# A change to a kernel

A Trainium2 kernel in raw Bass. Each change is traced through the code before it is run; then its result is given, and at the end why.

## The inputs

The reference program's inputs, by name, type and shape:

~~~text
x: float32 [64, 32, 512]
ctx_1024: float32 [64, 257, 512]
mask_Bx1x1xS2_fk0: float32 [64, 1, 1, 257]
L0_xattn_Wq: float32 [512, 512]
L0_xattn_bq: float32 [512]
L0_xattn_Wk: float32 [512, 512]
L0_xattn_bk: float32 [512]
L0_xattn_Wv: float32 [512, 512]
L0_xattn_bv: float32 [512]
L0_xattn_Wo: float32 [512, 512]
L0_xattn_bo: float32 [512]
L0_attn_in_proj_w: float32 [512, 2048]
L0_attn_conv_w: float32 [1024, 1, 4]
L0_attn_conv_b: float32 [1024]
L0_attn_x_proj_w: float32 [1024, 33]
L0_attn_dt_w: float32 [1024]
L0_attn_dt_b: float32 [1024]
L0_attn_A_log: float32 [1024, 16]
L0_attn_D: float32 [1024]
L0_attn_out_proj_w: float32 [1024, 512]
L0_ffn_w1: float32 [2048, 512]
L0_ffn_b1: float32 [2048]
L0_ffn_w2: float32 [512, 2048]
L0_ffn_b2: float32 [512]
~~~

## The kernel

This version passes the check below. Parts that the changes do not touch are left out, as marked.

~~~python
from contextlib import ExitStack
import concourse.bass as bass
import numpy as np
from concourse import mybir
P = 128
ALU = mybir.AluOpType
ACT = mybir.ActivationFunctionType
AX = mybir.AxisListType
F32 = mybir.dt.float32
BF16 = mybir.dt.bfloat16
B, S, D = 64, 32, 512
KEYS = 257
H, DEPTH = 16, 32
DI, NS, TAPS = 1024, 16, 4
FF = 2048
DC, IC, FC = D // P, DI // P, FF // P
# ... lines 17 to 27 left out
def wait(engine, semaphore, value):
    if isinstance(value, int) and value <= 0:
        return
    engine.wait_ge(semaphore, value)
def perceiver_kernel(nc, x, ctx_kv, mask, Wq, bq, Wk, bk, Wv, bv, Wo, bo, Win, conv_w, conv_b, Wx,
# ... lines 33 to 42 left out
    with ExitStack() as ctx:
        def sem(name):
            return ctx.enter_context(nc.semaphore(name))
        bank = [ctx.enter_context(nc.psum_tensor(f"bank{i}", [P, 512], F32)) for i in range(8)]
        def keep(name, shape, dt=F32):
            return ctx.enter_context(nc.sbuf_tensor(name, shape, dt))
        idf = keep("idf", [P, P])
# ... lines 50 to 62 left out
        win_sb = sb("win_sb", [P, DC, 2 * DI])
        wx_sb = sb("wx_sb", [P, IC, 2 * NS + 1])
        wout_sb = sb("wout_sb", [P, IC, D])
# ... lines 66 to 72 left out
        xn2T = sb("xn2T", [P, DC, P])
# ... lines 74 to 76 left out
        zs = sb("zs", [P, IC, P])
# ... lines 78 to 84 left out
        xD = sb("xD", [P, IC, P])
        stats = sb("stats", [P, 3, 12])
        ln_out = sb("ln_out", [P, D])
# ... lines 88 to 131 left out
        xblk = sd("xblk", [P, DC, TB])
        hq = sd("hq", [P, 2, FC, P], BF16)
# ... lines 134 to 139 stand in the diff
        w2q = h_sb[:, 0:2, :].rearrange("p a b -> p (a b)").bitcast(BF16).rearrange("p (j f) -> p j f", f=FF)
        tail = w1qT[:, :, :].rearrange("p a b -> p (a b)").bitcast(F32).rearrange("p (n d) -> p n d", d=D)
# ... lines 142 to 175 left out
        k_copied = sem("k_copied")
# ... lines 177 to 180 left out
        scored = sem("scored")
# ... lines 182 to 201 left out
        xn2T_copied = sem("xn2T_copied")
        in_psum = sem("in_psum")
        xpad_ready = sem("xpad_ready")
# ... lines 205 to 212 left out
        dtrow_psum = sem("dtrow_psum")
        dtrow_copied = sem("dtrow_copied")
# ... lines 215 to 219 left out
        scan_step = sem("scan_step")
# ... lines 221 to 228 left out
        tail_kept = sem("tail_kept")
        tail_gated = sem("tail_gated")
        y_ready = sem("y_ready")
        out_psum = sem("out_psum")
        x2_ready = sem("x2_ready")
# ... lines 234 to 269 left out
        CHAIN = [(0, 0), (0, 1), (0, 2)]
        for c in range(1, IC):
# ... lines 272 to 347 stand in the diff
                    part.out_rows(PREV)
# ... lines 349 to 356 stand in the diff
                    part.ffn_prefetch()
            part.gate(LAST, IC - 1)
            part.out_part(LAST, IC - 1)
# ... lines 360 to 366 left out
        def schedule(part, engine):
# ... lines 368 to 386 left out
            def interval(ta, tm, to, more):
                here, front, back = ta is not None, tm is not None, to is not None
                for b in range(BT):
                    following = here and (b < BT - 1 or more)
                    g = ta * BT + b if here else None
                    keys = DC * (g + 2) if following else 0
# ... lines 393 to 401 left out
                    if b == 0 and front:
                        part.x1_write(tm)
                        part.mamba_norm(tm)
# ... lines 405 to 407 left out
                    if here:
                        part.scores(g, ta, b, to)
                    if following:
                        part.kv_transpose(g + 1, ta + 2 if b == BT - 1 else 0)
                        if not isinstance(g, int) or g + 2 < B:
# ... lines 413 to 419 stand in the diff
                    if b == 2 and here and more:
                        part.ln_q_rstd(ta + 1)
                    if b == 3 and back:
                        part.out_rstd(to)
                    if b > 0:
                        place("a")
                    if here:
                        part.softmax(g)
# ... lines 428 to 434 stand in the diff
                        part.ln_q_rows(ta + 1)
                    if b == 3 and here and more:
                        part.q_product(ta + 1)
# ... lines 438 to 443 stand in the diff
                        part.keys_copy(g + 1, 0)
# ... lines 445 to 459 stand in the diff
                        part.mamba_in(tm, keys)
# ... lines 461 to 467 stand in the diff
                    place("b")
                    if b > 0 and here:
                        part.transpose_p(g)
                    if b == 0 and front:
# ... lines 472 to 509 stand in the diff
                        part.values_copy(g + 1, 1)
# ... lines 511 to 519 stand in the diff
                    if b == 3 and front:
                        part.mamba_keep(tm)
                    if b == 3 and back:
                        part.out_transpose(to, keys)
                    if b == 3 and here:
                        part.wo_product(ta, keys)
# ... lines 526 to 532 left out
        class Part:
# ... lines 534 to 555 left out
            def scores(self, g, t, b, to): pass
# ... lines 557 to 559 left out
            def weigh_values(self, g, t, b): pass
            def wo_product(self, t, keys): pass
# ... lines 562 to 567 stand in the diff
            def mamba_taps(self, t, q): pass
            def mamba_conv(self, t): pass
            def mamba_silu(self, t): pass
            def mamba_gate(self, t, keys): pass
            def gate_silu(self, t): pass
            def mamba_bcd(self, t, keys): pass
            def rows_load(self, t, i): pass
            def mamba_keep(self, t): pass
            def dt_row(self, t, keys): pass
# ... lines 577 to 580 left out
            def mamba_skip(self, t): pass
            def decays(self, t, halves): pass
            def scans(self, t, steps): pass
            def mamba_gated(self, t): pass
            def kept_sum(self, t): pass
# ... lines 586 to 591 stand in the diff
            def feed(self, t, c):
                self.multiply(t, c)
                self.scan(t, c)
# ... lines 595 to 598 left out
            def out_rows(self, t): pass
            def out_max(self, t): pass
# ... lines 601 to 606 stand in the diff
            return bank[2 + n % 3][:, 0:256].bitcast(BF16).rearrange("p (k q) -> p k q", k=4)
        def wT_out(n):
# ... lines 609 to 626 left out
        def apart(engine):
            engine.sem_inc(passed, 1)
        BQKV_DMAS, EARLY_DMAS, OTHER_DMAS = 9, 2, 9
        @block.sync
        def _(sp):
            sp.dma_start(idf[:], ident_f).then_inc(ident_loaded, 16)
            sp.dma_start(ln_out[0:B, :], ctx_kv[:, KEYS - 1, :]).then_inc(last_rows, 16)
            class Loads(Part):
# ... lines 635 to 660 left out
                def load_x(self, t):
# ... lines 662 to 664 left out
                    if isinstance(t, int) and t == 0:
# ... lines 666 to 668 left out
                def mamba_bcd(self, t, keys):
                    for i in range(2):
                        wait(sp, bc_loaded[i], 16 * t)
# ... lines 672 to 677 stand in the diff
                            sp.wait_ge(tail_fed, item(PREV, IC - 1))
                        else:
                            sp.wait_ge(tail_weighed, 2 * item(PREV, IC - 1) + 2)
                    elif not (isinstance(t, int) and t == 0):
                        sp.wait_ge(scan_step, 4 * IC * (t - 1) + DONE[IC - 1, 2 * i])
                    apart(sp)
                    sp.dma_start(BC[:, NS * i:NS * (i + 1), :], bcd_dram[NS * i:NS * (i + 1)].partition_broadcast(P)
                                 ).then_inc(bc_loaded[i], 16)
                def out_sum(self, t):
                    sp.wait_ge(x2_ready, t + 1)
                    apart(sp)
# ... lines 689 to 730 left out
            def rest_of_setup():
# ... lines 732 to 743 left out
                sp.dma_start(wout_sb[:], Wout.rearrange("(c p) n -> p c n", p=P)).then_inc(w_loaded, 16)
                sp.dma_start(win_sb[:], Win.rearrange("(c p) n -> p c n", p=P)).then_inc(w_loaded, 16)
# ... lines 746 to 766 left out
        def _(pe):
# ... lines 768 to 774 left out
            class Products(Part):
# ... lines 776 to 778 left out
                def kv_transpose(self, g, rows):
                    pe.wait_ge(ctx_loaded, 16 * (g + 1))
                    for i in range(2):
                        if i == 0:
                            wait(pe, v_copied, 2 * g - 1 if not isinstance(g, int) or g else 0)
                            wait(pe, xnT_copied, 1 if isinstance(g, int) and g == 1 else rows)
# ... lines 785 to 791 left out
                def last_values(self):
                    pe.wait_ge(scored, DC)
# ... lines 794 to 798 left out
                def kv_keys(self, g, b, ta, tm, to, more):
                    if isinstance(g, int) and g == 0:
                        pe.wait_ge(wk_grouped, DC)
                        pe.wait_ge(lastT_copied, 1)
                    wait(pe, k_copied, DC * g)
                    for j in range(2):
                        if b == 0 and j == 0 and to is not None:
                            wait(pe, xn3T_copied, to)
                        if b == 0 and j == 1:
                            wait(pe, x1_ready, ta)
                        if b == 1 and tm is not None:
                            pe.wait_ge(xpad_ready, 2 * tm + j + 1)
                        if b == 2 and j == 0 and tm is not None:
                            pe.wait_ge(bcd_copied, tm + 1)
                        if b == 2 and j == 1 and tm is not None:
                            pe.wait_ge(dtrow_copied, tm + 1)
                        if b == 3 and tm is not None:
                            pe.wait_ge(zs_ready, 2 * tm + j + 1)
                        if b == 3 and j == 1 and more:
                            pe.wait_ge(q_ready, ta + 2)
                        for m in (2 * j, 2 * j + 1):
# ... lines 820 to 826 left out
                def kv_values(self, g, h):
                    if isinstance(g, int) and g == 0:
# ... lines 829 to 834 left out
                def scores(self, g, t, b, to):
                    if b == 0:
                        pe.wait_ge(q_ready, t + 1)
                    pe.wait_ge(k_copied, DC * (g + 1))
                    if isinstance(g, int) and g == 0:
                        pe.wait_ge(kcol_ready, 1)
                    if isinstance(g, int) and g == 1:
                        pe.wait_ge(last_vT_ready, 1)
                    if isinstance(g, int) and g == 3:
                        pe.wait_ge(bias_ready, 1)
                    wait(pe, o_copied, HC * g)
                    if b == 3 and to is not None:
                        pe.wait_ge(x2_ready, to + 1)
                    apart(pe)
                    for j in range(HC):
                        for m in range(DC):
# ... lines 851 to 855 left out
                def transpose_p(self, g):
                    for h in range(2):
                        for m in range(DC):
                            pe.wait_ge(p_ready, DC * g + m + 1)
                            last = pe.transpose(bank[2 + h][:, m * P:(m + 1) * P], Pr[:, m, h * P:(h + 1) * P], idf[:])
# ... lines 861 to 876 left out
                def wo_product(self, t, keys):
                    pe.wait_ge(o_copied, HC * BT * (t + 1))
                    wait(pe, k_copied, keys)
# ... lines 880 to 882 left out
                def q_transpose(self, t):
                    pe.wait_ge(ln_done[0], t + 1)
                    pe.wait_ge(v_copied, 1 if isinstance(t, int) and t == 0 else 2 * BT * t - 1)
                    for c in range(DC):
                        last = pe.transpose(bank[0][:, c * P:(c + 1) * P], ln_out[:, c * P:(c + 1) * P], idf[:])
                    last.then_inc(xnT_psum, 1)
                def q_product(self, t):
                    if isinstance(t, int) and t == 0:
                        pe.wait_ge(k_copied, DC)
                        pe.wait_ge(wq_scaled, DC + 1)
                    if not (isinstance(t, int) and t < 2):
                        pe.wait_ge(zs_ready, 2 * (t - 1))
                    pe.wait_ge(xnT_copied, t + 1)
                    for m in range(DC):
                        for c in range(DC):
# ... lines 898 to 912 stand in the diff
                        for c in range(DC):
                            n = (4 * q + e) * P
                            last = pe.matmul(bank[6 + q % 2][:, e * P:(e + 1) * P], win_sb[:, c, n:n + P],
# ... lines 916 to 921 stand in the diff
                    wait(pe, x1_ready, t + 1)
                    self.in_product(1)
                def mamba_gate(self, t, keys):
                    wait(pe, k_copied, keys - DC // 2)
                    pe.wait_ge(bcd_copied, t + 1)
                    self.in_product(2)
                    wait(pe, k_copied, keys)
                    pe.wait_ge(xpad_ready, 2 * (t + 1))
                    pe.wait_ge(dtrow_copied, t + 1)
                    self.in_product(3)
                def mamba_bcd(self, t, keys):
                    pe.wait_ge(xs_ready, t + 1)
                    wait(pe, k_copied, keys)
                    pe.wait_ge(xpad_ready, 2 * (t + 1))
# ... lines 936 to 939 left out
                def dt_row(self, t, keys):
                    pe.wait_ge(bcd_copied, t + 1)
                    wait(pe, k_copied, keys - DC if not isinstance(keys, int) or keys else 0)
                    pe.matmul(bank[7][:, 0:P], idf[0:2 * NS + 1, 2 * NS:2 * NS + 1].broadcast_to([2 * NS + 1, P]), bcd[:],
                              start=True, stop=True).then_inc(dtrow_psum, 1)
                def mamba_out(self, t):
                    pe.wait_ge(y_ready, t + 1)
                    for c in range(IC):
                        last = pe.matmul(bank[5][:], zs[:, c, :], wout_sb[:, c, :], start=(c == 0), stop=(c == IC - 1))
                    last.then_inc(out_psum, 1)
                def weights_transpose(self, pieces):
                    for n in pieces:
# ... lines 952 to 956 left out
                        for k in range(4):
                            src = (w1q[:, n, k * P:(k + 1) * P] if n < FC
# ... lines 959 to 965 stand in the diff
                        if n % (NS // 2) == 0:
                            pe.wait_ge(tail_weighed, 2 * i + 1 + n // (NS // 2))
                        pe.matmul(bank[i % 2][:, 0:P], idf[:], state(i)[:, n, :], start=(n == 0), stop=False)
                    pe.wait_ge(xsD_ready, t + 1)
                    pe.matmul(bank[i % 2][:, 0:P], idf[:], xD[:, c, :], start=False, stop=True).then_inc(tail_summed, 1)
                def out_part(self, t, c):
# ... lines 972 to 978 stand in the diff
                    pe.wait_ge(ln_done[2], t + 1)
                    wait(pe, k_copied, keys)
                    pe.wait_ge(zs_ready, 2 * NT if isinstance(t, int) and t == NT - 1 else 2 * (t + 2))
                    for c in range(DC):
                        last = pe.transpose(bank[6][:, c * P:(c + 1) * P], ln_out[:, c * P:(c + 1) * P], idf[:])
# ... lines 984 to 1020 left out
        def _(act):
            act.wait_ge(setup_pool, 2)
            class Functions(Part):
                def weights_transpose(self, pieces):
                    act.wait_ge(x1_ready, NT)
                    for n in pieces:
                        act.wait_ge(wT_psum, n + 1)
                        act.copy(wT_out(n), wT_in(n)).then_inc(wT_copied, 1)
# ... lines 1029 to 1038 left out
                def group_keys(self):
                    act.wait_ge(wk_loaded, 16)
                    for c in range(DC):
                        act.copy(grouped(wk_sb, c), ungrouped(0, c)).then_inc(wk_grouped, 1)
                def keys_copy(self, g, j):
# ... lines 1044 to 1047 left out
                    for m in (2 * j, 2 * j + 1):
                        act.activation(KT[:, m, 0:KF], bank[6 + j][:, (m % 2) * KF:(m % 2 + 1) * KF],
                                       ACT.Identity, bias=bqkv[:, 1, m:m + 1]).then_inc(k_copied, 1)
                def values_copy(self, g, h):
                    wait(act, o_psum, g)
                    act.wait_ge(v_psum, 2 * g + h + 1)
                    act.copy(V[:, h, :], bank[h][:]).then_inc(v_copied, 1)
# ... lines 1055 to 1057 left out
                def q_transpose(self, t):
                    act.wait_ge(xnT_psum, t + 1)
                    wait(act, q_psum, t)
                    act.copy(xnT[:].rearrange("p c q -> p (c q)"), bank[0][:]).then_inc(xnT_copied, 1)
                def softmax(self, g):
                    for m in range(DC):
                        act.wait_ge(scored, DC * g + m + 1)
# ... lines 1065 to 1073 left out
                def mamba_rows(self, t):
                    if isinstance(t, int) and t == 0:
                        act.wait_ge(bias_stored, 16)
                    wait(act, xnT_psum, tiles(t + 2))
                    wait(act, xn3T_psum, t - 1)
                    self.layernorm_rows(1, t, x1[:])
# ... lines 1080 to 1095 left out
                def weigh_values(self, g, t, b):
# ... lines 1097 to 1099 left out
                    for j in range(HC):
                        rows = slice(j * DEPTH, (j + 1) * DEPTH)
                        act.copy(oT[rows, :, b * S:(b + 1) * S],
                                 bank[4][rows, :].rearrange("p (m q) -> p m q", m=DC)[:, :, j * S:(j + 1) * S]
                                 ).then_inc(o_copied, 1)
                def transpose_p(self, g):
                    act.wait_ge(pt_psum, 2 * g + 1)
                    act.copy(PT[:, 0].rearrange("p m q -> p (m q)"), bank[2][:]).then_inc(pt_copied, 1)
                    act.wait_ge(pt_psum, 2 * g + 2)
                    act.copy(PT[:, 1].rearrange("p m q -> p (m q)"), bank[3][:]).then_inc(pt1_copied, 1)
                def mamba_transpose(self, t, keys):
                    if isinstance(t, int) and t == 0:
# ... lines 1112 to 1118 stand in the diff
                    act.wait_ge(in_psum, 4 * t + q + 1)
                    act.copy(xpad[:, 16 * q:16 * (q + 1), TAPS - 1:],
                             bank[6 + q][:].rearrange("p (e s) -> p e s", s=S)).then_inc(xpad_ready, 1)
                def mamba_taps(self, t, q):
                    if q == 0:
                        if isinstance(t, int) and t == 0:
# ... lines 1125 to 1127 left out
                    act.wait_ge(xpad_ready, 2 * t + q + 1)
# ... lines 1129 to 1133 left out
                def mamba_silu(self, t):
                    act.wait_ge(conv_done, (TAPS - 1) * IC * (t + 1))
                    act.activation(xs[:], xs[:], ACT.Silu).then_inc(xs_ready, 1)
                    act.preload_act_table_set("natural_log_exp_and_others")
                def mamba_bcd(self, t, keys):
# ... lines 1139 to 1141 left out
                    act.copy(bcd[:], bank[6][0:2 * NS + 1, 0:P]).then_inc(bcd_copied, 1)
                def dt_row(self, t, keys):
                    act.wait_ge(dtrow_psum, t + 1)
# ... lines 1145 to 1154 stand in the diff
                    act.wait_ge(dt_step, 10 * t + 8)
                    act.activation(soft_tmp, dt[:], ACT.Abs).then_inc(dt_act, 1)
# ... lines 1157 to 1161 left out
                def mamba_skip(self, t):
                    wait(act, y_ready, t)
                    act.wait_ge(xs_ready, t + 1)
                    for c in range(IC):
                        last = act.mul(xD[:, c, :], xs[:, c, :], chan[:, 3, c:c + 1])
                    last.then_inc(xsD_ready, 1)
                def decays(self, t, halves):
                    first = isinstance(t, int) and t == 0
# ... lines 1170 to 1176 stand in the diff
                            elif not first:
                                act.wait_ge(scan_step, 4 * IC * (t - 1) + DONE[IC - 2 + c, 1])
                        for n in range(NS // 2 * half, NS // 2 * (half + 1)):
                            last = act.activation(
                                dA[:, c % 2, n * BT:(n + 1) * BT, 1:],
                                dt[:, c, :].rearrange("p (b s) -> p b s", s=S)[:, :, 1:],
                                ACT.Exp, scale=A_sb[:, c, n:n + 1])
                        if half == 1:
                            last.then_inc(dA_ready, 1)
                def out_transpose(self, t, keys):
                    act.wait_ge(xn3T_psum, t + 1)
                    if not (isinstance(t, int) and t == 0):
                        act.wait_ge(xn3_stored, 16 * t)
                    act.copy(xn3T[:].rearrange("p c q -> p (c q)"), bank[6][:]).then_inc(xn3T_copied, 1)
            schedule(Functions(), act)
            act.wait_ge(x2_ready, NT)
# ... lines 1193 to 1209 left out
            act.copy(brow, bank[5][:]).then_inc(rows_copied, 1)
            act.copy(srow, bank[4][:]).then_inc(rows_copied, 1)
# ... lines 1212 to 1215 left out
        def _(pool):
# ... lines 1217 to 1219 left out
            def rstd(i, t):
# ... lines 1221 to 1223 left out
                pool.tensor_scalar(stats[:, i, 8:9], stats[:, i, 7:8], LN_EPS, None, ALU.add).then_inc(ln_rstd[i], 1)
# ... lines 1225 to 1230 left out
            class Side(Part):
                def kv_keys(self, g, b, ta, tm, to, more):
                    wait(pool, scored, DC * g)
                    pool.wait_ge(mask_loaded, 16 * (g + 1))
                    apart(pool)
                    pool.tensor_scalar(maskn[:], maskb[:], -NEG, 1.0, ALU.mult, ALU.mult).then_inc(mask_scaled, 1)
                def ln_q_rstd(self, t):
                    rstd(0, t)
                def residual(self, t):
# ... lines 1240 to 1243 left out
                    else:
                        pool.wait_ge(bias_loaded, 16 * BT * (t + 1))
                        apart(pool)
                        pool.tensor_tensor(xbo[:], x_sb[:], bo_sb[:], ALU.add).then_inc(xbo_ready, 1)
                def mamba_norm(self, t):
                    rstd(1, t)
                def scans(self, t, steps):
                    for k in steps:
                        c, op = CHAIN[k]
                        if op == 2 and not whole(c):
                            pool.wait_ge(scan_step, 4 * IC * t + k + 1)
# ... lines 1255 to 1285 left out
        def _(dve):
# ... lines 1287 to 1303 left out
            class Elementwise(Part):
# ... lines 1305 to 1377 left out
                def x1_write(self, t):
# ... lines 1379 to 1387 left out
                    else:
                        dve.tensor_tensor(x1[:], bank[7][:], xbo[:], ALU.add).then_inc(x1_ready, 1)
                def bias_table(self):
                    dve.wait_ge(bias_psum, 1)
                    dve.wait_ge(early_loaded, 16 * EARLY_DMAS)
                    dve.tensor_tensor(bias_rows, bank[5][0:B, :], bo_sb[0:B, :], ALU.add).then_inc(bias_ready, 1)
# ... lines 1394 to 1399 left out
                def mamba_conv(self, t):
                    dve.wait_ge(xpad_zeroed, t + 1)
                    for half in range(2):
                        for k in range(1, TAPS):
                            for c in range(4 * half, 4 * half + 4):
                                acc = xs[:, c, :].rearrange("p (b s) -> p b s", s=S)
                                src = xpad[:, c * BT:(c + 1) * BT, TAPS - 1 - k:TAPS - 1 - k + S]
                                tap = convw[:, c, TAPS - 1 - k:TAPS - k]
                                if k == 1:
                                    dve.wait_ge(tap_done, IC * t + c + 1)
                                else:
                                    dve.wait_ge(conv_done, (TAPS - 1) * (IC * t + 4 * half) + 4 * (k - 2) + c % 4 + 1)
                                dve.scalar_tensor_tensor(acc, src, tap, acc, ALU.mult, ALU.add).then_inc(conv_done, 1)
                def mamba_steps(self, t):
                    dve.wait_ge(dtrow_copied, t + 1)
                    wait(dve, dA_ready, IC * t)
                    for c in range(IC):
                        dve.tensor_scalar(dt[:, c, :], BC[:, 2 * NS, :], chan[:, 1, c:c + 1], chan[:, 2, c:c + 1],
                                          ALU.mult, ALU.add).then_inc(dt_step, 1)
                def mamba_dt(self, t):
                    for i, half in enumerate((slice(0, IC // 2), slice(IC // 2, IC))):
                        dve.wait_ge(dt_act, 4 * t + 3 + i)
                        dve.scalar_tensor_tensor(dt[:, half, :], dt[:, half, :], 0.0, soft_tmp[:, half, :],
                                                 ALU.max, ALU.add).then_inc(dt_step, 1)
                def mamba_u(self, t):
                    if isinstance(t, int) and t == LAST:
                        dve.wait_ge(tail_kept, 2)
                        dve.wait_ge(tail_fed, item(PREV, IC - 1))
                    else:
                        wait(dve, y_ready, t)
                    for i, half in enumerate((slice(0, IC // 2), slice(IC // 2, IC))):
                        dve.wait_ge(dt_step, 10 * t + 9 + i)
                        dve.wait_ge(xs_ready, t + 1)
                        dve.tensor_tensor(u[:, half, :], dt[:, half, :], xs[:, half, :], ALU.mult).then_inc(u_ready, 1)
                def last_sum(self, t, c):
                    tile = hb[:, c % 2]
                    dve.wait_ge(scan_step, 4 * IC * t + DONE[c, 2])
                    if not whole(c):
                        dve.wait_ge(hb_added[c % 2], 16 * ((IC // 2 - c % 2) * t + c // 2 + 1))
                    n = NS // 2 if whole(c) else NS // 4
                    done = (2 * IC + 1) * t + 2 * c
                    while n > 1:
                        dve.tensor_tensor(tile[:, 0:n, :], tile[:, 0:n, :], tile[:, n:2 * n, :], ALU.add
                                          ).then_inc(sum_step, 1)
                        done += 1
                        dve.wait_ge(sum_step, done)
                        n //= 2
                    return dve.tensor_tensor(u[:, c, :], tile[:, 0, :], tile[:, 1, :], ALU.add)
                def scans(self, t, steps):
                    for k in steps:
# ... lines 1450 to 1452 left out
                        if op == 0:
# ... lines 1454 to 1458 left out
                            if c >= 2:
                                dve.wait_ge(scan_step, 4 * IC * t + DONE[c - 2, 3])
                            elif not (isinstance(t, int) and t == 0):
                                dve.wait_ge(scan_step, 4 * IC * (t - 1) + DONE[IC - 2 + c, 3])
                            ins = dve.tensor_tensor(tile, u[:, c, :].unsqueeze(1).broadcast_to([P, NS, P]),
                                                    BC[:, 0:NS, :], ALU.mult)
                        elif op == 1:
                            dve.wait_ge(scan_step, 4 * IC * t + DONE[c, 0])
                            dve.wait_ge(dA_ready, IC * t + c + 1)
                            ins = dve.tensor_tensor_scan(flat, dA[:, c % 2].rearrange("p n s -> p (n s)"), flat, 0.0,
                                                         ALU.mult, ALU.add)
                        elif op == 2:
                            dve.wait_ge(scan_step, 4 * IC * t + DONE[c, 1])
                            if c == 0:
                                dve.wait_ge(bc_loaded[1], 16 * (t + 1))
                            ins = dve.tensor_tensor(tile, tile, BC[:, NS:2 * NS, :], ALU.mult)
                        else:
# ... lines 1476 to 1489 stand in the diff
                def scan(self, t, c):
                    i = item(t, c)
                    flat = state(i).rearrange("p n q -> p (n q)")
                    dve.wait_ge(tail_fed, i)
                    dve.wait_ge(dA_ready, IC * t + c + 1)
                    dve.tensor_tensor_scan(flat, dA[:, c % 2].rearrange("p n s -> p (n s)"), flat, 0.0,
                                           ALU.mult, ALU.add).then_inc(tail_scanned, 1)
                def weigh(self, t, c):
                    i = item(t, c)
                    if i == 0:
                        dve.wait_ge(scan_step, 4 * IC * t + DONE[c, 1])
                    else:
                        dve.wait_ge(tail_scanned, i)
                    if c == 0:
                        dve.wait_ge(bc_loaded[1], 16 * (t + 1))
                    for n in range(2):
                        half = slice(NS // 2 * n, NS // 2 * (n + 1))
                        dve.tensor_tensor(state(i)[:, half, :], state(i)[:, half, :],
# ... lines 1508 to 1524 stand in the diff
                        dve.sem_inc(y_ready, 1)
                def mamba_gated(self, t):
                    dve.wait_ge(scan_step, 4 * IC * (t + 1))
                    dve.wait_ge(xsD_ready, t + 1)
                    dve.tensor_tensor(u[:], u[:], xD[:], ALU.add).then_inc(y_step, 1)
                    dve.wait_ge(y_step, t + 1)
                    dve.wait_ge(zs_ready, 2 * (t + 1))
                    dve.tensor_tensor(zs[:], u[:], zs[:], ALU.mult).then_inc(y_ready, 1)
                def out_sum(self, t):
                    dve.wait_ge(out_psum, t + 1)
# ... lines 1535 to 1537 left out
                    dve.tensor_tensor_reduce(x2[:], bank[5][:], x2[:], 1.0, LOWEST, ALU.add, ALU.max,
                                             stats[:, 2, 11:12]).then_inc(x2_ready, 1)
                def out_norm(self, t):
                    dve.wait_ge(x2_ready, t + 1)
# ... lines 1542 to 1566 left out
            dve.tensor_tensor(fs[:, 7, :], fs[:, 7, :], fs[:, 5, :], ALU.mult).then_inc(f_scaled, 1)
# ... lines 1568 to 1584 left out
            dve.tensor_scalar(s2_col, fs[:, 3, 0:DC], fg[:, 5:6], None, ALU.mult).then_inc(bias_cols, 1)
# ... lines 1586 to 1588 left out
            dve.tensor_tensor(b2_col, b2_col, r2_col, ALU.mult).then_inc(bias_cols, 1)
            dve.wait_ge(bias_cols, 3)
            dve.tensor_scalar(b2_col, b2_col, ROUND, ROUND, ALU.add, ALU.subtract).then_inc(bias_cols, 1)
            dve.wait_ge(bias_cols, 4)
            dve.tensor_tensor(b2_col, b2_col, s2_col, ALU.mult).then_inc(bias_cols, 1)
# ... lines 1594 to 1597 left out
            def result_rows(j, q, stored):
# ... lines 1599 to 1601 left out
                dve.tensor_tensor(orow[:, r, :], bank[q][:], srow, ALU.mult).then_inc(row_step, 1)
                dve.wait_ge(row_step, j + 1)
                dve.wait_ge(xb_ready, j + 1)
                dve.tensor_tensor(orow[:, r, :], orow[:, r, :], x2r[:, q, :], ALU.add).then_inc(o_ready, 1)
# ... lines 1606 to 1648 left out
~~~

## The check

Each version is built for the chip and then run in the instruction-level simulator with its race detector on. The run must end, and the outputs must be finite and agree with the reference within bounds. A version can fail by a data race, a semaphore race, a deadlock, NaN or inf, wrong values, a read of memory that it has not written, or a refusal by the build. The simulator fills memory that was never written with NaN and refuses most reads of bytes that still belong to an earlier tile.

## Change 1, to the kernel above

~~~diff
--- before.py
+++ after.py
@@ -134,6 +134,7 @@
         xq = sd("xq", [P, NT * P // TB, DC, TB], BF16)
         fmx = sd("fmx", [P, NT * FC // 4])
         third.close()
+        zs_last = win_sb[:, 0, 0:DI].rearrange("p (c q) -> p c q", q=P)
         def state(i):
             return hb[:, (i + 1) % 2]
         w1q = h_sb[:, 2:4, :].rearrange("p a b -> p (a b)").bitcast(BF16).rearrange("p (i d) -> p i d", d=D)
@@ -272,76 +273,73 @@
             CHAIN += [(c, 0), (c, 1), (c, 2), (c - 1, 3)]
         CHAIN.append((IC - 1, 3))
         DONE = {step: k + 1 for k, step in enumerate(CHAIN)}
-        FINISH = {(0, "a"): range(13, 14), (0, "b"): range(14, 16), (0, "c"): range(16, 20),
-                  (1, "a"): range(20, 21), (1, "b"): range(21, 24), (1, "c"): range(24, 26), (1, "d"): range(26, 28),
-                  (2, "a"): range(28, 29), (2, "t"): range(29, 31), (2, "p"): range(31, 32)}
-        BEGIN = {(2, "w"): range(0, 1), (2, "d"): range(1, 3), (2, "e"): range(3, 4), (3, "a"): range(4, 5),
-                 (3, "b"): range(5, 7), (3, "c"): range(7, 9), (3, "d"): range(9, 11), (3, "e"): range(11, 13)}
-        FINISH_DECAYS = {(0, "a"): ((4, 1),), (0, "t"): ((5, 0), (5, 1)), (0, "w"): ((6, 0),), (1, "m"): ((6, 1),),
-                         (1, "w"): ((7, 0),), (1, "d"): ((7, 1),)}
-        BEGIN_DECAYS = {(2, "b"): ((0, 0),), (2, "p"): ((0, 1),), (2, "c"): ((1, 0),), (2, "w"): ((1, 1),),
-                        (3, "m"): ((2, 0),), (3, "n"): ((2, 1),), (3, "p"): ((3, 0),), (3, "w"): ((3, 1), (4, 0))}
+        FINISH = {(0, "a"): range(21, 22), (0, "b"): range(22, 25), (0, "c"): range(25, 28),
+                  (1, "a"): range(28, 29), (1, "t"): range(29, 31), (1, "p"): range(31, 32)}
+        BEGIN = {(1, "w"): range(0, 1), (1, "d"): range(1, 3), (1, "e"): range(3, 4), (2, "a"): range(4, 5),
+                 (2, "b"): range(5, 7), (2, "c"): range(7, 9), (2, "d"): range(9, 11), (2, "e"): range(11, 12),
+                 (3, "a"): range(12, 13), (3, "b"): range(13, 15), (3, "c"): range(15, 17), (3, "d"): range(17, 19),
+                 (3, "e"): range(19, 21)}
+        FINISH_DECAYS = {(0, "n"): ((6, 1),), (0, "t"): ((7, 0), (7, 1))}
+        BEGIN_DECAYS = {(1, "b"): ((0, 0),), (1, "p"): ((0, 1),), (1, "c"): ((1, 0),), (1, "w"): ((1, 1),),
+                        (2, "m"): ((2, 0),), (2, "n"): ((2, 1),), (2, "p"): ((3, 0),), (2, "w"): ((3, 1),),
+                        (3, "m"): ((4, 0),), (3, "n"): ((4, 1),), (3, "p"): ((5, 0),), (3, "w"): ((5, 1), (6, 0))}
         LAST, PREV = NT - 1, NT - 2
         def item(t, c):
-            return c - 3 if t == PREV else c + 5
+            return c - 5 if t == PREV else c + 3
         def tail(part):
             part.x1_write(LAST)
             part.mamba_norm(LAST)
             part.weights_load()
             part.kept_sum(PREV)
-            part.weigh(PREV, 3)
-            part.decays(PREV, ((4, 1),))
+            part.decays(PREV, ((6, 1), (7, 0)))
             part.mamba_rows(LAST)
+            part.mamba_turn(LAST, 0)
             part.mamba_transpose(LAST, 0)
             part.mamba_in(LAST, 0)
-            part.feed(PREV, 4)
-            part.decays(PREV, ((5, 0), (5, 1)))
-            part.gate_kept(PREV)
-            part.gate(PREV, 3)
-            part.weigh(PREV, 4)
+            part.weigh(PREV, 5)
+            part.sum_states(PREV, 5)
+            part.decays(PREV, ((7, 1),))
+            part.feed(PREV, 6)
             part.mamba_pad(LAST, 0)
             part.mamba_taps(LAST, 0)
             part.mamba_pad(LAST, 1)
             part.mamba_taps(LAST, 1)
-            part.feed(PREV, 5)
+            part.weigh(PREV, 6)
             part.mamba_conv(LAST)
-            part.decays(PREV, ((6, 0), (6, 1)))
+            part.gate(PREV, 5)
             part.mamba_silu(LAST)
             part.mamba_bcd(LAST, 0)
             part.dt_row(LAST, 0)
-            part.gate(PREV, 4)
-            part.weigh(PREV, 5)
-            part.feed(PREV, 6)
-            part.decays(PREV, ((7, 0), (7, 1)))
-            part.gate(PREV, 5)
-            part.weigh(PREV, 6)
             part.multiply(PREV, 7)
+            part.sum_states(PREV, 6)
             part.rows_load(LAST, 0)
+            part.scan(PREV, 7)
             part.mamba_steps(LAST)
             part.mamba_softplus(LAST)
-            part.scan(PREV, 7)
             part.weigh(PREV, 7)
+            part.gate(PREV, 6)
             part.rows_load(LAST, 1)
             part.mamba_gate(LAST, 0)
+            part.gate_kept(PREV)
             part.mamba_dt(LAST)
             part.decays(LAST, ((0, 0), (0, 1)))
             part.mamba_u(LAST)
-            part.gate(PREV, 6)
-            part.multiply(LAST, 0)
+            part.sum_states(PREV, 7)
+            part.feed(LAST, 0)
+            part.decays(LAST, ((1, 0), (1, 1)))
+            part.gate_silu(LAST)
             part.gate(PREV, 7)
+            part.weigh(LAST, 0)
+            part.mamba_skip(LAST)
+            part.sum_states(LAST, 0)
             part.mamba_out(PREV)
-            part.scan(LAST, 0)
-            part.decays(LAST, ((1, 0), (1, 1)))
-            part.mamba_skip(LAST)
-            part.gate_silu(LAST)
-            part.weigh(LAST, 0)
             for c in range(1, IC):
                 part.feed(LAST, c)
                 if c + 1 < IC:
                     part.decays(LAST, ((c + 1, 0), (c + 1, 1)))
                 for n in range(6 * (c - 2), min(2 * FC, 6 * (c - 1)), 3) if c > 1 else ():
                     part.weights_transpose(range(n, min(2 * FC, n + 3)))
-                if c == 1:
+                if c == 2:
                     part.out_sum(PREV)
                     part.out_norm(PREV)
                     part.out_rstd(PREV)
@@ -349,8 +347,12 @@
                     part.out_max(PREV)
                 part.gate(LAST, c - 1)
                 part.weigh(LAST, c)
-                part.out_part(LAST, c - 1)
-                if c == 1:
+                part.sum_states(LAST, c)
+                if c == 2:
+                    part.out_part(LAST, 0)
+                if c > 1:
+                    part.out_part(LAST, c - 1)
+                if c == 2:
                     part.out_transpose(PREV, 0)
                     part.mamba_keep(LAST)
                 if c == IC - 1:
@@ -413,7 +415,7 @@
                             part.load_context(g + 2)
                     if b == 0 and here and more:
                         part.load_x(ta + 1)
-                    if b == 2 and front:
+                    if b == 1 and front:
                         part.dt_row(tm, keys)
                     if b == 1 and here and more:
                         part.ln_q(ta + 1)
@@ -428,7 +430,7 @@
                     if b == 0:
                         place("a")
                     place("m")
-                    if b == 2 and front:
+                    if b == 1 and front:
                         part.rows_load(tm, 0)
                         part.mamba_steps(tm)
                     if b == 2 and here and more:
@@ -438,6 +440,9 @@
                         part.q_spread(ta + 1)
                     if following:
                         part.kv_keys(g + 1, b, ta, tm, to, more)
+                    if b == 0 and front:
+                        part.mamba_rows(tm)
+                        part.mamba_turn(tm, keys)
                     if following and b == 0:
                         part.kv_values(g + 1, 0)
                     if following and b > 0:
@@ -445,15 +450,13 @@
                     if here:
                         part.normalise(g)
                     if b == 0 and front:
-                        part.mamba_rows(tm)
+                        part.mamba_transpose(tm, keys)
                     if following and b == 0:
                         part.keys_copy(g + 1, 0)
                     place("n")
                     if following:
                         part.keys_copy(g + 1, 1)
                     place("k")
-                    if b == 0 and front:
-                        part.mamba_transpose(tm, keys)
                     if b == 0 and here:
                         part.transpose_p(g)
                     if b == 0 and front:
@@ -461,7 +464,7 @@
                     place("t")
                     if b == 0 and front:
                         part.mamba_pad(tm, 0)
-                    if b == 2 and front:
+                    if b == 1 and front:
                         part.mamba_softplus(tm)
                         part.mamba_gate(tm, keys)
                         part.mamba_dt(tm)
@@ -472,38 +475,38 @@
                         part.mamba_taps(tm, 0)
                         part.mamba_pad(tm, 1)
                         part.mamba_taps(tm, 1)
-                    if b == 1 and front:
-                        part.mamba_silu(tm)
                     place("p")
                     if b == 3 and back:
                         part.out_rows(to)
                     if b == 3 and front:
                         part.mamba_skip(tm)
-                    if b == 2 and front:
+                    if b == 1 and front:
                         part.rows_load(tm, 1)
                     if following and b > 0:
                         part.kv_values(g + 1, 0)
                     if following:
                         part.values_copy(g + 1, 0)
+                    if b == 0 and front:
+                        part.mamba_conv(tm)
                     place("c")
                     if b == 3 and back:
                         part.out_max(to)
-                    if b == 0 and front:
-                        part.mamba_conv(tm)
-                    if b == 2 and back:
+                    if b == 1 and back:
                         part.mamba_gated(to)
-                    if b == 2 and front:
+                    if b == 1 and front:
                         part.mamba_u(tm)
                     if here:
                         part.weigh_values(g, ta, b)
                     if b == 0 and here and not front:
                         part.last_values()
+                    if b == 0 and front:
+                        part.mamba_silu(tm)
                     if b == 2 and here and not front:
                         part.bias_table()
                     place("w")
-                    if b == 2 and back:
+                    if b == 1 and back:
                         part.mamba_out(to)
-                    if b == 2 and front:
+                    if b == 1 and front:
                         part.gate_silu(tm)
                     if following:
                         part.kv_values(g + 1, 1)
@@ -511,9 +514,9 @@
                     if b == 2 and here and more:
                         part.q_transpose(ta + 1)
                     place("d")
-                    if b == 1 and front:
+                    if b == 0 and front:
                         part.mamba_bcd(tm, keys)
-                    if b == 2 and back:
+                    if b == 1 and back:
                         part.out_sum(to)
                         part.out_norm(to)
                     place("e")
@@ -562,6 +565,7 @@
             def x1_write(self, t): pass
             def mamba_norm(self, t): pass
             def mamba_rows(self, t): pass
+            def mamba_turn(self, t, keys): pass
             def mamba_transpose(self, t, keys): pass
             def mamba_in(self, t, keys): pass
             def mamba_pad(self, t, q): pass
@@ -586,6 +590,7 @@
             def multiply(self, t, c): pass
             def scan(self, t, c): pass
             def weigh(self, t, c): pass
+            def sum_states(self, t, c): pass
             def gate_kept(self, t): pass
             def gate(self, t, c): pass
             def out_part(self, t, c): pass
@@ -601,6 +606,8 @@
             def out_transpose(self, t, keys): pass
             def top_spread(self): pass
             def ffn_prefetch(self): pass
+        def gates(t):
+            return zs_last if t == LAST else zs[:]
         def tile_rows(t):
             return bass.ds(t * P, P)
         def wT_in(n):
@@ -672,6 +679,7 @@
                     sp.wait_ge(bcd_copied, t + 1)
                     sp.dma_start(bcd_dram, bcd[:]).then_inc(bcd_stored, 16)
                     sp.wait_ge(bcd_stored, 16 * (t + 1))
+                    apart(sp)
                 def rows_load(self, t, i):
                     if isinstance(t, int) and t == LAST:
                         if i == 0:
@@ -898,15 +906,15 @@
                             last = pe.matmul(bank[7][:, m * P:(m + 1) * P], wq_sb[:, c, m * P:(m + 1) * P],
                                              xnT[:, c, :], start=(c == 0), stop=(c == DC - 1))
                     last.then_inc(q_psum, 1)
-                def mamba_transpose(self, t, keys):
+                def mamba_turn(self, t, keys):
                     if isinstance(t, int) and t == 0:
                         pe.wait_ge(w_loaded, 16 * OTHER_DMAS)
                     pe.wait_ge(ln_done[1], t + 1)
-                    wait(pe, k_copied, keys - DC // 2)
+                    wait(pe, x2_ready, t - 1)
                     if not (isinstance(t, int) and t < 2):
                         pe.wait_ge(xn3T_copied, t - 1)
                     for c in range(DC):
-                        last = pe.transpose(bank[6][:, c * P:(c + 1) * P], ln_out[:, c * P:(c + 1) * P], idf[:])
+                        last = pe.transpose(bank[5][:, c * P:(c + 1) * P], ln_out[:, c * P:(c + 1) * P], idf[:])
                     last.then_inc(xn2T_psum, 1)
                 def in_product(self, q):
                     for e in range(4):
@@ -916,6 +924,7 @@
                                              xn2T[:, c, :], start=(c == 0), stop=(c == DC - 1))
                     last.then_inc(in_psum, 1)
                 def mamba_in(self, t, keys):
+                    wait(pe, k_copied, keys - DC // 2)
                     pe.wait_ge(xn2T_copied, t + 1)
                     self.in_product(0)
                     wait(pe, k_copied, keys)
@@ -959,7 +968,7 @@
                                    else w2q[:, (n - FC) // 4, (4 * ((n - FC) % 4) + k) * P:(4 * ((n - FC) % 4) + k + 1) * P])
                             last = pe.transpose(bank[2 + n % 3][:, 64 * k:64 * (k + 1)].bitcast(BF16), src, idb[:])
                         last.then_inc(wT_psum, 1)
-                def weigh(self, t, c):
+                def sum_states(self, t, c):
                     i = item(t, c)
                     wait(pe, tail_gated, i - 1)
                     for n in range(NS):
@@ -972,7 +981,7 @@
                     if c == 0:
                         pe.wait_ge(x2_ready, t)
                     pe.wait_ge(tail_gated, item(t, c) + 1)
-                    last = pe.matmul(bank[5][:], zs[:, c, :], wout_sb[:, c, :], start=(c == 0), stop=(c == IC - 1))
+                    last = pe.matmul(bank[5][:], gates(t)[:, c, :], wout_sb[:, c, :], start=(c == 0), stop=(c == IC - 1))
                     if c == IC - 1:
                         last.then_inc(out_psum, 1)
                 def out_transpose(self, t, keys):
@@ -1112,7 +1121,7 @@
                         act.wait_ge(w_loaded, 16 * OTHER_DMAS)
                     act.wait_ge(xn2T_psum, t + 1)
                     wait(act, in_psum, 4 * t)
-                    act.copy(xn2T[:].rearrange("p c q -> p (c q)"), bank[6][:]).then_inc(xn2T_copied, 1)
+                    act.copy(xn2T[:].rearrange("p c q -> p (c q)"), bank[5][:]).then_inc(xn2T_copied, 1)
                 def mamba_pad(self, t, q):
                     if q == 0:
                         wait(act, dt_step, 10 * t)
@@ -1145,10 +1154,12 @@
                     wait(act, dt_step, 10 * t)
                     act.copy(BC[:, 2 * NS, :], bank[7][:, 0:P]).then_inc(dtrow_copied, 1)
                 def gate_silu(self, t):
-                    wait(act, out_psum, t)
+                    if not (isinstance(t, int) and t == LAST):
+                        wait(act, out_psum, t)
+                    tile = zs_last if isinstance(t, int) and t == LAST else zs[:]
                     for i in range(2):
                         act.wait_ge(in_psum, 4 * t + i + 3)
-                        act.activation(zs[:, 4 * i:4 * (i + 1), :].rearrange("p e q -> p (e q)"), bank[6 + i][:],
+                        act.activation(tile[:, 4 * i:4 * (i + 1), :].rearrange("p e q -> p (e q)"), bank[6 + i][:],
                                        ACT.Silu).then_inc(zs_ready, 1)
                     act.preload_act_table_set("natural_log_exp_and_others")
                 def mamba_softplus(self, t):
@@ -1170,7 +1181,7 @@
                     for c, half in halves:
                         if half == 0:
                             act.wait_ge(dt_step, 10 * t + (9 if c < IC // 2 else 10))
-                            if isinstance(t, int) and (t == LAST or t == PREV and c >= 6):
+                            if isinstance(t, int) and t == LAST:
                                 act.wait_ge(tail_scanned, item(t, c) - 2)
                             elif c >= 2:
                                 act.wait_ge(scan_step, 4 * IC * t + DONE[c - 2, 1])
@@ -1476,14 +1487,14 @@
                             ins = self.last_sum(t, c)
                         ins.then_inc(scan_step, 1)
                 def kept_sum(self, t):
-                    self.last_sum(t, 2).then_inc(scan_step, 1)
+                    self.last_sum(t, 4).then_inc(scan_step, 1)
                 def multiply(self, t, c):
                     i = item(t, c)
                     if c == 0:
                         dve.wait_ge(u_ready, 2 * (t + 1))
                         dve.wait_ge(bc_loaded[0], 16 * (t + 1))
                     if i == 1:
-                        dve.wait_ge(scan_step, 4 * IC * t + DONE[3, 1] + 1)
+                        dve.wait_ge(scan_step, 4 * IC * t + DONE[5, 1] + 1)
                     wait(dve, tail_summed, i - 1)
                     dve.tensor_tensor(state(i), u[:, c, :].unsqueeze(1).broadcast_to([P, NS, P]), BC[:, 0:NS, :],
                                       ALU.mult).then_inc(tail_fed, 1)
@@ -1508,17 +1519,17 @@
                                           BC[:, NS + NS // 2 * n:NS + NS // 2 * (n + 1), :], ALU.mult
                                           ).then_inc(tail_weighed, 1)
                 def gate_kept(self, t):
-                    dve.wait_ge(scan_step, 4 * IC * t + DONE[3, 1] + 1)
+                    dve.wait_ge(scan_step, 4 * IC * t + DONE[5, 1] + 1)
                     dve.wait_ge(xsD_ready, t + 1)
-                    dve.tensor_tensor(u[:, 0:3, :], u[:, 0:3, :], xD[:, 0:3, :], ALU.add).then_inc(tail_kept, 1)
+                    dve.tensor_tensor(u[:, 0:5, :], u[:, 0:5, :], xD[:, 0:5, :], ALU.add).then_inc(tail_kept, 1)
                     dve.wait_ge(tail_kept, 1)
                     dve.wait_ge(zs_ready, 2 * (t + 1))
-                    dve.tensor_tensor(zs[:, 0:3, :], u[:, 0:3, :], zs[:, 0:3, :], ALU.mult).then_inc(tail_kept, 1)
+                    dve.tensor_tensor(zs[:, 0:5, :], u[:, 0:5, :], zs[:, 0:5, :], ALU.mult).then_inc(tail_kept, 1)
                 def gate(self, t, c):
                     i = item(t, c)
                     dve.wait_ge(tail_summed, i + 1)
                     dve.wait_ge(zs_ready, 2 * (t + 1))
-                    dve.tensor_tensor(zs[:, c, :], bank[i % 2][:, 0:P], zs[:, c, :], ALU.mult).then_inc(tail_gated, 1)
+                    dve.tensor_tensor(gates(t)[:, c, :], bank[i % 2][:, 0:P], gates(t)[:, c, :], ALU.mult).then_inc(tail_gated, 1)
                     if t == PREV and c == IC - 1:
                         dve.wait_ge(tail_kept, 2)
                         dve.wait_ge(tail_gated, i + 1)
~~~

### Trace

1. Hunks in the diff's order.
- `zs_last` is a view of `win_sb[:, 0, 0:DI]`, shape [P, 8, 128].
- `FINISH`, `BEGIN` and the decay tables move scans earlier. `item` becomes c-5 / c+3.
- `tail` is reordered, with a new `mamba_turn` and a new `sum_states`.
- In `interval`, `dt_row`, `rows_load`, `mamba_steps`, `mamba_softplus`, `mamba_gate`, `mamba_dt`, `mamba_u`, `gate_silu`, `mamba_gated`, `mamba_out` and `out_sum` move from b == 2 to b == 1. `mamba_silu` and `mamba_bcd` move from b == 1 to b == 0.
- `Part` gains stubs, and `gates(t)` picks `zs_last` for `LAST`.
- SP gains an `apart(sp)`.
- The LayerNorm transpose goes from bank 6 to bank 5, with a wait on `x2_ready`. `mamba_in` takes the wait on `k_copied`.
- `gate_silu`, `decays`, `kept_sum`, `multiply`, `gate_kept`, `gate` and `out_part` follow the new split.
- No hunk touches `kv_keys` or `scores` in the PE class.

2. Does `zs_last` overwrite weights still needed? `in_product(q)` reads columns (4q+e)·128. Products 0 and 1 cover columns 0 to 1023, and products 2 and 3 cover 1024 to 2047. ACT writes the first half after `act.wait_ge(in_psum, 4 * t + i + 3)` with i = 0, which is product 2 done. The Trainium skill (TensorE page) states that matmuls complete in program order, so products 0 and 1 are finished. Columns above 1023 are not written. This closes. `gates(LAST)` is first read by `gate`, which waits `zs_ready` at 2(t+1), so the bytes are written by then.

3. Do the chain counts agree? `CHAIN` holds (0,0),(0,1),(0,2), then four entries per c, so c = 5 occupies 19 to 22. `BEGIN` ends with `range(19, 21)`, so k = 20 is (5,1) and DONE[5,1] = 21. `kept_sum` does `last_sum(t, 4)` and makes 22. `multiply` at i = 1 waits for DONE[5,1] + 1 = 22, so this matches. `FINISH` resumes at 21 and ends at 31. The decays cover (0,0) to (6,0) at the front and (6,1),(7,0),(7,1) at the back. None is missing.

4. Can the tail lock up? PREV items are c = 5, 6, 7 → 0, 1, 2, and LAST c = 0 → 3. `decays(LAST, (0,0))` waits for `tail_scanned` 1, produced by the scan of PREV 6, which stands earlier. `sum_states(PREV, 7)` waits for `tail_gated` 1 from `gate(PREV, 5)`, also earlier. `sum_states(LAST, 0)` waits for 2, from `gate(PREV, 6)`. `mamba_u(LAST)` waits for `tail_kept` 2, and `gate_kept` stands before it. `mamba_skip(LAST)` waits for `y_ready`, which `gate(PREV, 7)` supplies without needing the new xD. No cycle appears.

5. Is bank 5 safe for `mamba_turn(tm)` at b == 0? The previous reader of a `mamba_out` result there is `out_sum(tm - 2)`, and `wait(pe, x2_ready, t - 1)` covers it. The bias table's read of bank 5 is covered by `scores` at g == 3, which waits `bias_ready`. ACT's `xn2T` copy is waited for by `mamba_in` before PE goes on. This use closes on the printed lines.

6. What happens to bank 7 at b == 1? With tm = 0, PE now issues `dt_row(tm)` at b == 1: `pe.matmul(bank[7][:, 0:P], ...)`, which raises `dtrow_psum` to 1. ACT answers with `act.copy(BC[:, 2 * NS, :], bank[7][:, 0:P]).then_inc(dtrow_copied, 1)`. PE then reaches `kv_keys(g + 1, 1, ...)` in the same b. Its products for m = 2, 3 go to bank 7, since `keys_copy` reads `bank[6 + j]`. The waits there are `k_copied` at DC·g for earlier keys, and for b == 1 `pe.wait_ge(xpad_ready, 2 * tm + j + 1)`, which is 2 at j = 1.

7. Could one of those waits imply `dtrow_copied`? `xpad_ready` 2 comes from `mamba_pad(tm, 1)` at b == 0, before `mamba_bcd`. `k_copied` at DC·g counts the keys copied for the group before g + 1, which ACT finished in the previous b. The wait `if b == 2 and j == 1 ...: pe.wait_ge(dtrow_copied, tm + 1)` still fires only at b == 2. In the old order `dt_row` stood at b == 2, just before those products. Now the products at b == 1 can write bank 7 while ACT has not read the row, and nothing orders the two. Lines 820 to 826 inside the m loop are left out, and the verdict does not assume a wait there, since the per-b waits are all printed above them.

8. Is bank 6 exposed in the same way? `mamba_bcd` fills bank 6 at b == 0, and `kv_keys` writes bank 6 at b == 1. In between, `dt_row` on PE waits `bcd_copied` at tm + 1. This one closes.

9. Next, the gate products. `mamba_gate(tm)` at b == 1 fills banks 6 and 7 after the key copies, and ACT's `gate_silu` reads them in the later part of b == 1. At b == 2 `kv_keys` waits `bcd_copied` and `dtrow_copied`, both already met. The wait on `zs_ready` at 2·tm + j + 1 stays at `b == 3`. The intervening `scores` waits for `k_copied` at DC(g+1) and `o_copied` at HC·g, and their ACT instructions come before `gate_silu`. So key products at b == 2 may overwrite unread gate sums.

10. Finally bank 5 against `scores`. `out_sum(to)` reads `bank[5]` on DVE and now stands at b == 1. The passing code guarded with `if b == 3 and to is not None: pe.wait_ge(x2_ready, to + 1)`, one b after the old place. That wait suggests `scores` writes bank 5, though lines 851 to 855 are left out. At b == 2 no such wait exists, so a third exposure of the same kind is likely.

11. Does the detector meet this before values go bad? The Trainium skill (PSUM page) says that TensorE writing and ScalarE reading one bank and quadrant together is a collision, and the hardware does not arbitrate. The accesses of steps 6 and 9 are unordered on every schedule, because the semaphore graph has no edge. The first is met in the first interval that has a front tile and following keys, long before outputs. The forecast is an unordered access pair on bank 7, with the gate banks behind it. The tail and the view over `win_sb` look sound.

Verdict before the run: it fails with a data race (chance of passing: 4 in 100).

### Result

The version failed with a data race.

~~~text
PsumBankConflict: PSUM bank conflict (core 0): PE WRITE(bank7) and the earlier Activation READ(bank7) both use PSUM bank 7, partitions 0-31, and nothing orders them: the earlier instruction is Activation instruction #166 and engine PE is only synchronized with Activation instructions through #165.
Prior Instruction I-4243 : ACT TensorCopy wait:S[dtrow_psum]>=1 out=[dt.float32@BC_set+4096:[[4224, 128], [1, 128]]] in=[dt.float32@bank7_set:[[512, 128], [1, 128]]]  update:S[dtrow_copied]++1
Current Instruction I-1208 :  PE Matmult wait:S[xpad_ready]>=2 out=[dt.float32@bank7_set:[[512, 128], [1, 256]]] in=[dt.float32@ctxT_set:[[1024, 128], [1, 256]], dt.float32@wk_sb_set+256:[[2048, 128], [1, 128]]] start_tensor_calc=True stop_tensor_calc=False tile_size=(128, 128) tile_position=(0, 0) 
~~~

## Trying a fix

Step 6 found it: I-1208 writes bank7 after only `xpad_ready` 2, while I-4243, Activation #166, reads it and raises `dtrow_copied`. Moving `dt_row` to b == 1 left `kv_keys` unmoved. Its waits and those of steps 9 and 10 must each come one b earlier.

~~~diff
--- before.py
+++ after.py
@@ -815,11 +815,9 @@
                         if b == 0 and j == 1:
                             wait(pe, x1_ready, ta)
-                        if b == 1 and tm is not None:
-                            pe.wait_ge(xpad_ready, 2 * tm + j + 1)
-                        if b == 2 and j == 0 and tm is not None:
+                        if b == 1 and j == 0 and tm is not None:
                             pe.wait_ge(bcd_copied, tm + 1)
-                        if b == 2 and j == 1 and tm is not None:
+                        if b == 1 and j == 1 and tm is not None:
                             pe.wait_ge(dtrow_copied, tm + 1)
-                        if b == 3 and tm is not None:
+                        if b == 2 and tm is not None:
                             pe.wait_ge(zs_ready, 2 * tm + j + 1)
                         if b == 3 and j == 1 and more:
@@ -852,5 +850,5 @@
                         pe.wait_ge(bias_ready, 1)
                     wait(pe, o_copied, HC * g)
-                    if b == 3 and to is not None:
+                    if b == 2 and to is not None:
                         pe.wait_ge(x2_ready, to + 1)
                     apart(pe)
~~~

The key products now follow ACT's copy of the row at b == 1 and both gate reads at b == 2; `scores` at b == 2 follows the moved `out_sum`. The dropped `xpad_ready` wait is covered by `mamba_bcd`, which already waits for it. Each awaited increment stands earlier in the schedule, so no cycle is expected. The remaining risk is a second fault in the left-out lines or the reordered tail, which the first message may have hidden. Chance of passing: 80 in 100.

The patched version passed the check.

The run confirms that the patched waits satisfy the check; the patched version was not run on a chip. It cures bank 7's missing order and keeps the earlier schedule. "must each come one b earlier" is too strong: the `xpad_ready` wait was dropped, and `dt_row` already makes PE wait for `bcd_copied`. The `zs_ready` and `x2_ready` moves, which rest partly on left-out lines, were not tested alone.

## Why change 1 failed

The rule is that PE may not write a PSUM bank while an ACT read of the same bank and quadrant is unordered. Before the change, `dt_row` and the wait on `dtrow_copied` stood in the same b.

A chip is at risk too. The Trainium skill (PSUM page) says a TensorE write against a ScalarE read in one bank and quadrant raises an error and gives wrong data. Without an overlap, the keys could still replace the dt row.

The trace in hindsight. The forecast was right, by the reported cause: steps 6 and 7 decided it. Step 5's "This use closes on the printed lines" is not shown. It omits the scores of group g, which step 10 itself suspects in bank 5. The order likely holds: `mamba_turn` waits for `ln_done[1]`, and ACT's `softmax(g)`, which waits for `scored` up to DC·(g + 1), stands before `mamba_rows`. The increment inside `layernorm_rows` is left out, so this is inferred; the patched version passed with `mamba_turn` unedited. Step 9, and step 11's "unordered on every schedule" for it, are unproved. ACT's `values_copy(g + 1, 1)` follows `gate_silu`, and the left-out half of `kv_transpose` may wait for it. Step 10 rested on left-out lines. The patched version guards the places of steps 9 and 10, with `zs_ready` and `x2_ready` at b == 2, but its pass does not show that either was a fault.

To carry over. When a producer and its copy out of a shared PSUM bank move to an earlier slot of a software pipeline, check that the bank's next writer still waits for the copy: a slot-indexed wait that guarded it must move with them unless another wait already gives that order. For a transpose sent to another bank, list every engine still reading that bank, the current group's scores included.
